# A change to a kernel

A Trainium2 kernel in Tile for eight cores. Each change is traced through the code before it is run; then its result is given, and at the end why.

## The inputs

From the reference program:

~~~python
kernel_name = 'mk_adj_resnorm_d2_adj_r2_90cfc2'
~~~

The reference program's inputs, by name, type and shape, before any split over the cores:

~~~text
x: bfloat16 [4096, 128]
adj: bfloat16 [4096, 4096]
L0_gnn_x2: bfloat16 [4096, 128]
L0_gnn_eps1: bfloat16 [1]
L0_gnn_eps2: bfloat16 [1]
L0_gnn_W1: bfloat16 [3, 128, 128]
L0_gnn_b1: bfloat16 [3, 128]
L0_gnn_W2: bfloat16 [3, 128, 128]
L0_gnn_b2: bfloat16 [3, 128]
L0_gnn_Wm: bfloat16 [128, 256]
L0_gnn_bm: bfloat16 [128]
L1_gnn_gcn_w: bfloat16 [128, 128]
L1_gnn_gcn_b: bfloat16 [128]
L1_gnn_ln_g: bfloat16 [128]
L1_gnn_ln_b: bfloat16 [128]
L1_gnn_w_in: bfloat16 [128, 512]
L1_gnn_conv_w: bfloat16 [256, 4]
L1_gnn_conv_b: bfloat16 [256]
L1_gnn_w_xp: bfloat16 [256, 40]
L1_gnn_w_dt: bfloat16 [8, 256]
L1_gnn_b_dt: bfloat16 [256]
L1_gnn_A_log: bfloat16 [256, 16]
L1_gnn_D_skip: bfloat16 [256]
L1_gnn_w_out: bfloat16 [256, 128]
~~~

## The kernel

This version passes the check below.

~~~python
from contextlib import ExitStack
import concourse.bass as bass
from concourse import mybir
from concourse.masks import make_identity
BF = mybir.dt.bfloat16
F32 = mybir.dt.float32
AF = mybir.ActivationFunctionType
ALU = mybir.AluOpType
GROUP = [list(range(8))]
N = 4096
KB = 32
NS = 2
W = 259
OD, EV = 2, 131
EPS = 1e-5
def input_shard_spec():
    return {}
def kernel(tc, ins, outs):
    nc = tc.nc
    out = outs[0]
    pid_s = nc.sync.partition_id()
    pid_v = nc.vector.partition_id()
    pid_g = nc.gpsimd.partition_id()
    ET = mybir.EngineType
    with (
        tc.tile_pool(name="cst", bufs=1) as cst,
        tc.tile_pool(name="big", bufs=1) as big,
        tc.tile_pool(name="wk", bufs=2) as wk,
        tc.tile_pool(name="ps", bufs=1, space=bass.MemoryType.PSUM) as ps,
        ExitStack() as late,
        tc.manual_schedule(engines={ET.PE, ET.Activation, ET.DVE, ET.Pool, ET.SP}),
    ):
        early = ExitStack()
        st1 = early.enter_context(tc.tile_pool(name="st1", bufs=1))
        ps1 = early.enter_context(tc.tile_pool(name="ps1", bufs=1, space=bass.MemoryType.PSUM))
        def mm(o, l, r, st=True, sp=True):
            nc.tensor.matmul(o, l, r, start=st, stop=sp)
        nc.scalar.preload_act_table_set("natural_log_exp_and_others")
        adj = ins["adj"]
        adj_v = adj[:, :].rearrange("(b p two) k -> b two p k", p=128, two=2)
        adj_n = [st1.tile([128, N], BF, name="adjn", bufs=4) for _ in range(2 * NS)]
        def load_adj(i, pieces):
            w = N // pieces
            for c in range(pieces):
                nc.sync.dma_start(
                    out=adj_n[i][:, c * w:(c + 1) * w],
                    in_=adj_v[bass.ds(pid_s + (i // 2) * 8, 1), i % 2, :, c * w:(c + 1) * w].rearrange("u p k -> (u p) k"),
                )
        xk = st1.tile([128, 16, 2, 128], BF, name="xk")
        x2k = st1.tile([128, 16, 2, 128], BF, name="x2k")
        halo = st1.tile([6, N], BF, name="halo")
        def load_x(t, name):
            v = ins[name][:, :].rearrange("(b p two) f -> p b two f", p=128, two=2)
            for c in range(2):
                nc.sync.dma_start(out=t[:, 8 * c:8 * c + 8], in_=v[:, 8 * c:8 * c + 8])
        load_adj(0, 4)
        load_x(xk, "x")
        load_adj(1, 4)
        load_x(x2k, "L0_gnn_x2")
        load_adj(2, 2)
        load_adj(3, 2)
        wrap = nc.sync.snap((pid_s * 256 + (N - 3)) % N)
        nc.sync.dma_start(out=halo[0:3, :], in_=adj[bass.ds(wrap, 3), :])
        nc.sync.dma_start(out=halo[3:6, :], in_=adj[bass.ds(pid_s * 256 + 2045, 3), :])
        ident = cst.tile([128, 128], BF, name="ident")
        make_identity(nc, ident[:])
        gd = nc.gpsimd.dma_start
        w_nat = cst.tile([128, 8, 128], BF, name="w_nat")
        for t, name in enumerate(("L0_gnn_W1", "L0_gnn_W2")):
            gd(out=w_nat[:, 3 * t:3 * t + 3, :], in_=ins[name][:, :, :].rearrange("l o f -> o l f"))
        gd(out=w_nat[:, 6:8, :], in_=ins["L0_gnn_Wm"][:, :].rearrange("o (t f) -> o t f", t=2))
        bcol_b = cst.tile([128, 9], BF, name="bcol_b")
        for t, name in enumerate(("L0_gnn_eps1", "L0_gnn_eps2")):
            gd(out=bcol_b[:, 6 + t:7 + t], in_=ins[name][:].rearrange("(u o) -> u o", u=1).to_broadcast([128, 1]))
        for t, name in enumerate(("L0_gnn_b1", "L0_gnn_b2")):
            gd(out=bcol_b[:, 3 * t:3 * t + 3], in_=ins[name][:, :].rearrange("l o -> o l"))
        bm_b = cst.tile([128, 128], BF, name="bm_b")
        gd(out=bm_b[:], in_=ins["L0_gnn_bm"][:].rearrange("(u o) -> u o", u=1).to_broadcast([128, 128]))
        gd(out=bcol_b[:, 8:9], in_=ins["L1_gnn_gcn_b"][:].rearrange("(p o) -> p o", o=1))
        OFF_CB, OFF_DT = 0, 256
        brow = cst.tile([128, 512], BF, name="brow")
        nc.vector.memset(brow[:], 0.0)
        w_xp = cst.tile([128, 2, 40], BF, name="w_xp")
        gd(out=w_xp[:], in_=ins["L1_gnn_w_xp"][:, :].rearrange("(a p) k -> p a k", p=128))
        w_in = cst.tile([128, 512], BF, name="w_in")
        gd(out=w_in[:], in_=ins["L1_gnn_w_in"][:, :])
        def late_weights():
            gd(out=cw_b[:], in_=ins["L1_gnn_conv_w"][:, :].rearrange("(a p) k -> p a k", p=128))
            gd(out=w_dt[:], in_=ins["L1_gnn_w_dt"][:, :])
            alog_v = ins["L1_gnn_A_log"][:, :].rearrange("(a c h d) n -> c (d n) a h", a=2, c=8, h=2)
            for a in range(2):
                gd(out=alog_b[:, 2 * a:2 * a + 2], in_=alog_v[bass.ds(pid_g, 1), :, a, :].rearrange("u p h -> (u p) h"))
            for o, name in ((OFF_CB, "L1_gnn_conv_b"), (OFF_DT, "L1_gnn_b_dt")):
                gd(out=brow[0:1, o:o + 256], in_=ins[name][:].rearrange("(u o) -> u o", u=1))
            gd(out=gcn_w[:], in_=ins["L1_gnn_gcn_w"][:, :])
            for t, name in enumerate(("L1_gnn_ln_g", "L1_gnn_ln_b")):
                gd(out=lng_b[:, t:t + 1], in_=ins[name][:].rearrange("(p o) -> p o", o=1))
            gd(out=dsk_b[:], in_=ins["L1_gnn_D_skip"][:].rearrange("(a p) -> p a", p=128))
            gd(out=w_out[:], in_=ins["L1_gnn_w_out"][:, :].rearrange("(a p) o -> p a o", p=128))
        cw_b = cst.tile([128, 2, 4], BF, name="cw_b")
        w_dt = cst.tile([8, 256], BF, name="w_dt")
        alog_b = cst.tile([128, 4], BF, name="alog_b")
        gcn_w = cst.tile([128, 128], BF, name="gcn_w")
        lng_b = cst.tile([128, 2], BF, name="lng_b")
        dsk_b = cst.tile([128, 2], BF, name="dsk_b")
        w_out = cst.tile([128, 2, 128], BF, name="w_out")
        ones = cst.tile([128, 256], BF, name="ones")
        nc.vector.memset(ones[:], 1.0)
        mean_m = cst.tile([128, 128], BF, name="mean_m")
        nc.vector.memset(mean_m[:], 1.0 / 128)
        eighth = cst.tile([128, 128], BF, name="eighth")
        nc.vector.memset(eighth[:], 0.125)
        epsc = cst.tile([128, 1], F32, name="epsc")
        nc.vector.memset(epsc[:], EPS)
        c40 = cst.tile([128, 1], F32, name="c40")
        nc.vector.memset(c40[:], 40.0)
        hmask = cst.tile([128, 8], F32, name="hmask")
        nc.vector.memset(hmask[:], 1.0)
        nc.vector.memset(hmask[:, 0:1], 0.0)
        states = [cst.tile([128, 2 + NS * 1024], BF, name=f"state{q}") for q in range(4)]
        for q in range(4):
            nc.vector.memset(states[q][:, 0:2], 0.0)
        cas = [cst.tile([128, 514], BF, name=f"cas{i}") for i in range(4)]
        for c in cas:
            nc.vector.memset(c[:, 0:1], 0.0)
            nc.vector.memset(c[:, 513:514], 0.0)
        xs_dt = [cst.tile([128, 8, 128], BF, name=f"xsdt{j}") for j in range(NS)]
        for t in xs_dt:
            nc.vector.memset(t[64:128].rearrange("p r m -> p (r m)"), 0.0)
        xs_du = [cst.tile([32, 8, 256], BF, name=f"xsdu{j}") for j in range(NS)]
        bcs = [cst.tile([128, 4, 8, 128], BF, name=f"bcs{j}") for j in range(NS)]
        hm = cst.tile([128, 1], F32, name="hm")
        cen_m = cst.tile([128, 128], BF, name="cen_m")
        w_t = cst.tile([128, 8, 128], BF, name="w_t")
        bcol = cst.tile([128, 9], F32, name="bcol")
        xb = cst.tile([128, NS, 2, 128], BF, name="xb")
        def setup_l0():
            nc.vector.tensor_copy(hm[:], hmask[:, bass.ds(pid_v, 1)])
            nc.vector.tensor_tensor(cen_m[:], ident[:], mean_m[:], ALU.subtract)
            pt = ps.tile([128, 8, 128], BF, name="pt", tag="c", bufs=2)
            for i in range(8):
                nc.tensor.transpose(pt[:, i, :], w_nat[:, i, :], ident[:])
            nc.scalar.copy(w_t[:], pt[:])
        def setup_cols():
            nc.vector.tensor_copy(bcol[:], bcol_b[:])
            nc.vector.tensor_scalar(bcol[:, 6:8], bcol[:, 6:8], 2.0, None, ALU.add)
        def setup_res():
            for j in range(NS):
                nc.vector.tensor_tensor(
                    xb[:, j], xk[:, bass.ds(pid_v + 8 * j, 1)].rearrange("p u two f -> p (u two) f"),
                    bm_b[:].unsqueeze(1).to_broadcast([128, 2, 128]), ALU.add)
        e0 = cst.tile([128, 4, 128], BF, name="e0")
        e1 = cst.tile([128, 4, 128], BF, name="e1")
        es = cst.tile([128, 4, 128], BF, name="es")
        rsel = cst.tile([128, 2, 4, 128], BF, name="rsel")
        a_sc = cst.tile([128, 4], F32, name="a_sc")
        mrow = cst.tile([128, W], BF, name="mrow")
        nc.vector.memset(mrow[:], 0.0)
        lnb_m = cst.tile([128, W], BF, name="lnb_m")
        lng = cst.tile([128, 2], F32, name="lng")
        dsk = cst.tile([128, 2], F32, name="dsk")
        cw = cst.tile([128, 2, 4], F32, name="cw")
        diag = cst.tile([128, 4, 2, 128], BF, name="diag")
        w_k = cst.tile([128, 4, 2, 128], BF, name="w_k")
        xdt_t = cst.tile([8, 2, 128], BF, name="xdt_t")
        w_c = cst.tile([128, 2, 256], BF, name="w_c")
        w_bc = cst.tile([128, 2, 2, 128], BF, name="w_bc")
        def setup_bc():
            for t in range(2):
                for a in range(2):
                    nc.gpsimd.tensor_copy(
                        w_bc[:, a, t, :].rearrange("p (d n) -> p d n", n=16),
                        w_xp[:, a, 8 + 16 * t:24 + 16 * t].unsqueeze(1).to_broadcast([128, 8, 16]),
                    )
        def setup_sel():
            for t, e in ((0, e0), (1, e1)):
                nc.gpsimd.tensor_copy(
                    e[:].rearrange("p (a h) (d n) -> p a (h d) n", a=2, n=16),
                    ident[:, 0:64].rearrange("p (a e c) -> p e a c", a=2, e=2)[:, t].unsqueeze(3).to_broadcast([128, 2, 16, 16]),
                )
            nc.gpsimd.tensor_add(es[:], e0[:], e1[:])
        def setup_diag():
            nc.gpsimd.tensor_copy(cw[:], cw_b[:])
            for k in range(4):
                for a in range(2):
                    nc.gpsimd.tensor_scalar(diag[:, k, a, :], ident[:], cw[:, a, k:k + 1], 0.0, ALU.mult, ALU.add)
        def setup_wk(k):
            pk = ps.tile([128, 2, 128], F32, name="pk", tag="c", bufs=2)
            for a in range(2):
                mm(pk[:, a, :], ones[:, 0:128], diag[:, k, a, :])
            nc.vector.tensor_tensor(w_k[:, k, :, :], pk[:], w_in[:, 0:256].rearrange("p (a c) -> p a c", a=2), ALU.mult)
        def setup_wc1():
            pt = ps.tile([8, 2, 128], BF, name="pt8", tag="c", bufs=2)
            for a in range(2):
                nc.tensor.transpose(pt[:, a, :], w_xp[:, a, 0:8], ident[:])
            nc.vector.tensor_copy(xdt_t[:], pt[:])
        def setup_wc2():
            pk = ps.tile([128, 2, 256], F32, name="pk2", tag="c", bufs=2)
            for a in range(2):
                mm(pk[:, a, :], xdt_t[:, a, :], w_dt[:])
            nc.scalar.copy(w_c[:], pk[:])
        def setup_rsel(t):
            pt = ps.tile([128, 4, 128], BF, name="pt", tag="g0")
            for q in range(4):
                nc.tensor.transpose(pt[:, q, :], (e0, e1)[t][:, q, :], ident[:])
            nc.scalar.copy(rsel[:, t, :, :], pt[:])
        def setup_a():
            nc.scalar.activation(a_sc[:], alog_b[:], AF.Exp)
            nc.vector.tensor_scalar(a_sc[:], a_sc[:], -1.0, None, ALU.mult)
            nc.vector.tensor_copy(lng[:], lng_b[:])
            nc.vector.tensor_copy(dsk[:], dsk_b[:])
            for c0, c1 in ((0, OD), (EV - 1, EV)):
                nc.vector.tensor_scalar(mrow[0:1, c0:c1], hm[0:1, :].to_broadcast([1, c1 - c0]), 1e30, -1e30, ALU.mult, ALU.add)
            nc.vector.tensor_copy(lnb_m[:], lng_b[:, 1:2].to_broadcast([128, W]))
            nc.vector.tensor_scalar(lnb_m[:, 0:OD], lnb_m[:, 0:OD], hm[:], None, ALU.mult)
            nc.vector.tensor_scalar(lnb_m[:, EV - 1:EV], lnb_m[:, EV - 1:EV], hm[:], None, ALU.mult)
        adj_t = big.tile([128, KB, NS * W], BF, name="adj_t")
        x_new = cst.tile([128, NS, 2, 128], BF, name="x_new")
        x_all = big.tile([128, 16, 2, 128], BF, name="x_all")
        g_ps = [ps.tile([128, W], F32, name=f"g{j}", tag=f"g{j}") for j in range(NS)]
        axs = [ps1.tile([128, 2, 128], F32, name="ax", tag="ax", bufs=2) for i in range(4)]
        def layer_norm(srcs, dsts):
            n = len(srcs)
            mv = wk.tile([128, n, 2], F32, name="mv")
            for i, src in enumerate(srcs):
                st = wk.tile([128, 6], F32, name="st")
                nc.vector.bn_stats(st[:], src)
                nc.vector.bn_aggr(mv[:, i, :], st[:])
            yield
            lv = wk.tile([128, n, 1], F32, name="lv")
            nc.scalar.activation(lv[:], mv[:, :, 1:2], AF.Ln, bias=epsc[:])
            nc.scalar.activation(lv[:], lv[:], AF.Exp, scale=-0.5)
            yield
            for i in range(n):
                nc.vector.tensor_scalar(dsts[i], srcs[i], mv[:, i, 0:1], lv[:, i, :], ALU.subtract, ALU.mult)
        def l1_products(i, j, r0=0, r1=8):
            for r in range(r0, r1):
                b, two = (i // 2) * 8 + r, i % 2
                mm(g_ps[j][:], x_all[:, b, two, :], adj_t[:, 2 * b + two, j * W:(j + 1) * W], i == 0 and r == 0, i == 3 and r == 7)
        def tcol(i):
            return (i // 2) * W + (EV, OD)[i % 2]
        def tr(i, b):
            pt = ps.tile([128, 8, 128], BF, name="pt", tag="t", bufs=2)
            for k in range(8):
                kb = b * 8 + k
                src = adj_n[i][:, (kb // 2) * 256:(kb // 2 + 1) * 256].rearrange("p (m two) -> p two m", two=2)[:, kb % 2, :]
                nc.tensor.transpose(pt[:, k, :], src, ident[:])
            dst = adj_t[:, b * 8:(b + 1) * 8, tcol(i):tcol(i) + 128]
            if b % 2:
                nc.scalar.copy(dst, pt[:])
            else:
                nc.vector.tensor_copy(dst, pt[:])
        def prod(i, g):
            t = g // 4
            for kb in range((g % 4) * 8, (g % 4) * 8 + 8):
                mm(axs[i][:, t, :], (xk, x2k)[t][:, kb // 2, kb % 2, :], adj_t[:, kb, tcol(i):tcol(i) + 128], kb == 0, kb == KB - 1)
        def l0_chain(i):
            j, two = i // 2, i % 2
            hs = []
            for t in range(2):
                h = wk.tile([128, 128], BF, name=f"h{t}", bufs=3)
                if t == 0:
                    nc.scalar.mul(h[:], axs[i][:, t, :], bcol[:, 6:7])
                else:
                    nc.vector.tensor_scalar(h[:], axs[i][:, t, :], bcol[:, 7:8], None, ALU.mult)
                hs.append(h)
            yield
            for l in range(3):
                for t in range(2):
                    pl = ps.tile([128, 128], F32, name="pl", tag="c", bufs=2)
                    mm(pl[:], w_t[:, 3 * t + l, :], hs[t][:])
                    h = wk.tile([128, 128], BF, name=f"h{t}", bufs=3)
                    if t == 0:
                        nc.scalar.activation(h[:], pl[:], AF.Relu, bias=bcol[:, 3 * t + l:3 * t + l + 1])
                    else:
                        nc.vector.tensor_scalar(h[:], pl[:], bcol[:, 3 * t + l:3 * t + l + 1], 0.0, ALU.add, ALU.max)
                    hs[t] = h
                yield
            pl = ps.tile([128, 128], F32, name="pl", tag="c", bufs=2)
            mm(pl[:], ident[:], xb[:, j, two, :], True, False)
            for t in range(2):
                mm(pl[:], hs[t][:], w_t[:, 6 + t, :], False, t == 1)
            yield from layer_norm([pl[:]], [x_new[:, j, two, :]])
            dst = x_all[:, j * 8:(j + 1) * 8, two, :]
            with tc.collective(replica_groups=GROUP, shared_outs=[dst], sems=1) as cc:
                (sem,) = cc.sems
                inc = cc.remote_dma_broadcast_einops(dst, x_new[:, j, two, :], remote_sem=sem, repeat="R p f -> S p R f")
                cc.wait_inc(sem, inc, acquire=[dst])
            yield
        def halo_cols():
            pt = ps.tile([128, KB, 6], BF, name="pth", tag="t", bufs=2)
            for kb in range(KB):
                src = halo[:, (kb // 2) * 256:(kb // 2 + 1) * 256].rearrange("p (m two) -> p two m", two=2)[:, kb % 2, :]
                nc.tensor.transpose(pt[:, kb, :], src, ident[0:6, 0:6])
            for j in range(NS):
                nc.vector.tensor_copy(adj_t[:, :, j * W:j * W + 1], pt[:, :, 3 * j:3 * j + 1])
                nc.vector.tensor_copy(adj_t[:, :, j * W + 1:j * W + 2], pt[:, :, 3 * j + 2:3 * j + 3])
                nc.vector.tensor_copy(adj_t[:, :, j * W + EV - 1:j * W + EV], pt[:, :, 3 * j + 1:3 * j + 2])
        late_weights()
        setup_sel()
        setup_bc()
        setup_diag()
        for b in range(4):
            tr(0, b)
        setup_l0()
        for g in range(4):
            prod(0, g)
        tr(1, 0)
        tr(1, 1)
        prod(1, 0)
        tr(1, 2)
        prod(1, 1)
        tr(1, 3)
        prod(1, 2)
        prod(1, 3)
        for g in range(4, 8):
            prod(0, g)
        setup_cols()
        c0, c1, c2, c3 = (l0_chain(i) for i in range(4))
        next(c0)
        for g in range(4):
            prod(1, 4 + g)
            tr(2, g)
            next(c0)
            if g == 1:
                setup_res()
        next(c1)
        prod(2, 0)
        next(c0)
        prod(2, 1)
        tr(3, 0)
        next(c1)
        next(c0)
        prod(2, 2)
        tr(3, 1)
        next(c1)
        prod(2, 3)
        prod(2, 4)
        tr(3, 2)
        next(c1)
        prod(2, 5)
        tr(3, 3)
        next(c1)
        prod(2, 6)
        next(c1)
        prod(2, 7)
        next(c1)
        next(c2)
        halo_cols()
        prod(3, 0)
        prod(3, 1)
        next(c2)
        prod(3, 2)
        next(c2)
        prod(3, 3)
        next(c2)
        prod(3, 4)
        next(c2)
        prod(3, 5)
        next(c2)
        prod(3, 6)
        next(c2)
        prod(3, 7)
        next(c3)
        l1_products(0, 0, 0, 4)
        next(c3)
        l1_products(0, 0, 4, 8)
        next(c3)
        l1_products(0, 1, 0, 4)
        next(c3)
        l1_products(0, 1, 4, 8)
        next(c3)
        l1_products(1, 0, 0, 4)
        next(c3)
        l1_products(1, 0, 4, 8)
        next(c3)
        l1_products(1, 1)
        for k in range(4):
            setup_wk(k)
        setup_wc1()
        setup_a()
        l1_products(2, 0)
        setup_wc2()
        l1_products(3, 0)
        early.close()
        sc = late.enter_context(tc.tile_pool(name="sc", bufs=2, reuse_waits="tile"))
        ps2 = late.enter_context(tc.tile_pool(name="ps2", bufs=1, space=bass.MemoryType.PSUM, reuse_waits="tile"))
        zg = cst.tile([128, NS, 2, 2, 128], BF, name="zg")
        skip = cst.tile([128, NS, 2, 2, 128], BF, name="skip")
        kept = {}
        def chain(j):
            def pst(shape, name, tag=None):
                return ps.tile(shape, F32, name=name, tag=tag or ("c", "t")[j], bufs=1 if tag else 2)
            gt = wk.tile([128, W], BF, name="gt")
            nc.scalar.copy(gt[:], g_ps[j][:])
            yield
            ph = pst([128, W], "ph")
            if j == 0:
                mm(ph[:], ones[:, 0:128], mrow[:], True, False)
            mm(ph[:], gcn_w[:], gt[:], j == 1, True)
            hr = wk.tile([128, W], BF, name="hr")
            nc.scalar.activation(hr[:], ph[:], AF.Relu, bias=bcol[:, 8:9])
            yield
            pc = pst([128, W], "pc")
            mm(pc[:], cen_m[:], hr[:])
            sq = wk.tile([128, W], BF, name="sq")
            nc.scalar.activation(sq[:], pc[:], AF.Square)
            yield
            pv = pst([128, W], "pv")
            mm(pv[:], mean_m[:], sq[:])
            rs = wk.tile([128, W], F32, name="rsw")
            nc.scalar.activation(rs[:], pv[:], AF.Ln, bias=epsc[:])
            nc.scalar.activation(rs[:], rs[:], AF.Exp, scale=-0.5)
            yield
            hn = wk.tile([128, W], BF, name="hn")
            nc.vector.tensor_tensor(hn[:], pc[:], rs[:], ALU.mult)
            h = wk.tile([128, W], BF, name="hln")
            if j == 0:
                nc.vector.scalar_tensor_tensor(h[:], hn[:], lng[:, 0:1], lnb_m[:], ALU.mult, ALU.add)
            else:
                nc.vector.tensor_scalar(h[:], hn[:], lng[:, 0:1], lng[:, 1:2], ALU.mult, ALU.add)
            yield
            taps = ((OD - 2, EV - 1, OD - 1, EV), (EV - 1, OD - 1, EV, OD))
            ev = wk.tile([128, 2, 256], F32, name="ev")
            u = wk.tile([128, 2, 2, 128], BF, name="u")
            uf = u[:].rearrange("p a e m -> p a (e m)")
            pxs = []
            for a in range(2):
                px = pst([128, 2, 128], "px")
                pxf = px[:].rearrange("p e m -> p (e m)")
                mm(pxf, brow[:, OFF_CB + a * 128:OFF_CB + (a + 1) * 128], ones[:, 0:256], True, False)
                for e in range(2):
                    for k in range(4):
                        mm(px[:, e, :], w_k[:, k, a, :], h[:, taps[e][k]:taps[e][k] + 128], False, e == 1 and k == 3)
                nc.vector.tensor_scalar(ev[:, a, :], pxf, -40.0, None, ALU.max)
                pxs.append(pxf)
            yield
            for a in range(2):
                nc.scalar.activation(ev[:, a, :], ev[:, a, :], AF.Exp, scale=-1.0)
            for a in range(2):
                nc.scalar.activation(ev[:, a, :], ev[:, a, :], AF.Ln, bias=1.0)
            for a in range(2):
                nc.scalar.activation(ev[:, a, :], ev[:, a, :], AF.Exp, scale=-1.0)
                nc.vector.tensor_tensor(uf[:, a, :], pxs[a], ev[:, a, :], ALU.mult)
            yield
            pd = pst([128, 2, 256], "pd")
            pbc = pst([128, 2, 256], "pbc")
            for o in range(2):
                mm(pd[:, o, :], brow[:, OFF_DT + o * 128:OFF_DT + (o + 1) * 128], ones[:, 0:256], True, False)
                for a in range(2):
                    mm(pd[:, o, :], w_c[:, a, o * 128:(o + 1) * 128], uf[:, a, :], False, a == 1)
            for t in range(2):
                for a in range(2):
                    mm(pbc[:, t, :], w_bc[:, a, t, :], uf[:, a, :], a == 0, a == 1)
            bcb = wk.tile([128, 4, 128], BF, name="bcb")
            nc.vector.tensor_copy(bcb[:], pbc[:].rearrange("p t (e m) -> p (t e) m", e=2))
            yield
            av = wk.tile([128, 2, 256], F32, name="av")
            nc.scalar.activation(av[:], pd[:], AF.Abs)
            nc.scalar.activation(av[:], av[:], AF.Exp, scale=-1.0)
            nc.scalar.activation(av[:], av[:], AF.Ln, bias=1.0)
            sdt = wk.tile([128, 2, 2, 128], BF, name="sdt")
            nc.vector.scalar_tensor_tensor(sdt[:].rearrange("p a e m -> p a (e m)"), pd[:], 0.0, av[:], ALU.max, ALU.add)
            sdu = wk.tile([128, 2, 2, 128], BF, name="sdu")
            nc.vector.tensor_tensor(sdu[:], sdt[:], u[:], ALU.mult)
            kept[j] = (h, u, bcb, sdu, sdt)
            yield
        def exchange(j):
            h, u, bcb, sdu, sdt = kept[j]
            dt_d, du_d = xs_dt[j][0:64, :, :], xs_du[j][:]
            b_d, c_d = bcs[j][:, 0:2], bcs[j][:, 2:4]
            with tc.collective(replica_groups=GROUP, shared_outs=[dt_d, du_d, b_d, c_d], sems=4) as cc:
                s0, s1, s2, s3 = cc.sems
                inc_b = cc.remote_dma_broadcast_einops(b_d, bcb[:, 0:2, :], remote_sem=s2, repeat="R p g m -> S p g R m")
                inc_t = cc.remote_dma_broadcast_einops(
                    dt_d, sdt[:].rearrange("p a e m -> p (a e) m"), remote_sem=s0,
                    rearrange="R (S c) g m -> S (g c) R m", sizes=dict(S=8))
                inc_u = cc.remote_dma_broadcast_einops(
                    du_d, sdu[:].rearrange("p a e m -> p a (e m)"), remote_sem=s1,
                    rearrange="R (S c) a f -> S (a c) R f", sizes=dict(S=8))
                inc_c = cc.remote_dma_broadcast_einops(c_d, bcb[:, 2:4, :], remote_sem=s3, repeat="R p g m -> S p g R m")
                cc.wait_inc(s0, inc_t, acquire=[dt_d])
                cc.wait_inc(s1, inc_u, acquire=[du_d])
                cc.wait_inc(s2, inc_b, acquire=[b_d])
                cc.wait_inc(s3, inc_c, acquire=[c_d])
        skz = cst.tile([128, NS, 2, 2, 128], BF, name="skz")
        def gate(j):
            h, u, bcb, sdu, sdt = kept[j]
            pz = ps.tile([128, 2, 2, 128], F32, name="pz", tag="c", bufs=2)
            for a in range(2):
                for e in range(2):
                    mm(pz[:, a, e, :], w_in[:, 256 + a * 128:384 + a * 128], h[:, (EV, OD)[e]:(EV, OD)[e] + 128])
            pzf = pz[:].rearrange("p a e m -> p a (e m)")
            ez = wk.tile([128, 2, 256], F32, name="ez")
            nc.scalar.activation(ez[:], pzf, AF.Relu, bias=c40[:])
            nc.scalar.activation(ez[:], ez[:], AF.Exp, scale=-1.0, bias=c40[:])
            yield
            nc.scalar.activation(ez[:], ez[:], AF.Ln, bias=1.0)
            nc.scalar.activation(ez[:], ez[:], AF.Exp, scale=-1.0)
            yield
            nc.vector.tensor_tensor(zg[:, j].rearrange("p a e m -> p a (e m)"), pzf, ez[:], ALU.mult)
            pr = wk.tile([128, 128], BF, name="pr")
            nc.gpsimd.tensor_tensor(pr[:], bcb[:, 0, :], bcb[:, 2, :], ALU.mult)
            for a in range(2):
                nc.scalar.mul(skip[:, j, a], u[:, a], dsk[:, a:a + 1])
            yield
            pcb = ps.tile([128, 128], F32, name="pcb", tag="c", bufs=2)
            mm(pcb[:], eighth[:], pr[:])
            yield
            tcb = wk.tile([128, 2, 128], BF, name="tcb")
            nc.vector.tensor_tensor(tcb[:], sdu[:, :, 0, :], pcb[:].unsqueeze(1).to_broadcast([128, 2, 128]), ALU.mult)
            yield
            nc.gpsimd.tensor_tensor(skip[:, j, :, 0, :], skip[:, j, :, 0, :], tcb[:], ALU.add)
            yield
            nc.vector.tensor_tensor(skz[:, j], skip[:, j], zg[:, j], ALU.mult)
            yield
        steps = [(j, hf, q) for j in range(NS) for hf in range(2) for q in range(4)]
        NST = len(steps)
        live = {}
        def s_dma(s):
            j, hf, q = steps[s]
            r0 = 4 * hf
            ur = sc.tile([128, 4, 2, 128], BF, name="ur", bufs=4)
            nc.sync.dma_start(
                out=ur[:].rearrange("p r e m -> p (r e m)"),
                in_=xs_du[j][8 * q:8 * q + 8, r0:r0 + 4, :].rearrange("p r f -> p (r f)").unsqueeze(1).to_broadcast([8, 16, 1024]))
            live[s] = dict(ur=ur)
        def s_exp(s):
            j, hf, q = steps[s]
            d = live[s]
            xf = xs_dt[j][:, 4 * hf:4 * hf + 4, :].rearrange("p r m -> p (r m)")
            pa = ps2.tile([128, 2, 512], F32, name="pa")
            mm(pa[:, 0, :], e0[:, q, :], xf)
            mm(pa[:, 1, :], e1[:, q, :], xf)
            psm = ps.tile([128, 512], F32, name="psm", tag="g0")
            mm(psm[:], es[:, q, :], xf)
            d["a01"] = sc.tile([128, 2, 512], BF, name="a01", bufs=3)
            nc.scalar.activation(d["a01"][:], pa[:], AF.Exp, scale=a_sc[:, q:q + 1])
            d["ap"] = sc.tile([128, 512], F32, name="ap", bufs=3)
            nc.scalar.activation(d["ap"][:], psm[:], AF.Exp, scale=a_sc[:, q:q + 1])
        def s_bb(s):
            j, hf, q = steps[s]
            d = live[s]
            d["bb"] = sc.tile([128, 2, 512], BF, name="bb", bufs=3)
            nc.vector.tensor_tensor(
                d["bb"][:].rearrange("p e (r m) -> p e r m", r=4), d["ur"][:].rearrange("p r e m -> p e r m"),
                bcs[j][:, 0:2, 4 * hf:4 * hf + 4, :], ALU.mult)
        def s_pool(s):
            j, hf, q = steps[s]
            d = live[s]
            d["w"] = sc.tile([128, 512], BF, name="w", bufs=3)
            (nc.vector if s == 0 else nc.gpsimd).tensor_tensor(d["w"][:], d["bb"][:, 0, :], d["a01"][:, 1, :], ALU.mult)
            nc.gpsimd.tensor_tensor(
                cas[q][:, 1:513], bcs[j][:, 2, 4 * hf:4 * hf + 4, :].rearrange("p r m -> p (r m)"), d["a01"][:, 0, :], ALU.mult)
        def s_beta(s):
            d = live[s]
            d["pb"] = ps.tile([128, 512], F32, name="pb", tag="t", bufs=2)
            mm(d["pb"][:], ident[:], d["bb"][:, 1, :], True, False)
            mm(d["pb"][:], ident[:], d["w"][:], False, True)
        def s_scan(s):
            j, hf, q = steps[s]
            d = live[s]
            st = states[q]
            o = (2 * j + hf) * 512
            init = 0.0 if o == 0 else st[:, o + 1:o + 2]
            nc.vector.tensor_tensor_scan(st[:, o + 2:o + 514], d["ap"][:], d["pb"][:], init, ALU.mult, ALU.add)
        def s_y(s):
            j, hf, q = steps[s]
            d = live[s]
            st = states[q]
            o = (2 * j + hf) * 512
            d["y1"] = sc.tile([128, 512], BF, name="y1")
            c1 = bcs[j][:, 3, 4 * hf:4 * hf + 4, :].rearrange("p r m -> p (r m)")
            nc.vector.tensor_tensor(d["y1"][:], c1, st[:, o + 2:o + 514], ALU.mult)
            d["y0"] = sc.tile([128, 514], BF, name="y0")
            nc.vector.tensor_tensor(d["y0"][:], cas[q][:], st[:, o:o + 514], ALU.mult)
        ys = {}
        def s_out(s):
            j, hf, q = steps[s]
            d = live.pop(s)
            if q == 0:
                live["yp"] = ps.tile([128, 512], F32, name="yp", tag="g1")
            yp = live["yp"]
            mm(yp[:], rsel[:, 1, q, :], d["y1"][:], q == 0, False)
            mm(yp[:], rsel[:, 0, q, :], d["y0"][:, 1:513], False, q == 3)
            if q == 3:
                if hf == 0:
                    ys[j] = sc.tile([64, 8, 128], BF, name="ys")
                nc.scalar.copy(ys[j][:, 4 * hf:4 * hf + 4, :].rearrange("p r m -> p (r m)"), yp[0:64, :])
        def finish(j):
            yr = sc.tile([128, 4, 128], BF, name="yr")
            with tc.collective(replica_groups=GROUP, shared_outs=[yr[:]], sems=1) as cc:
                (sem,) = cc.sems
                inc = cc.remote_dma_broadcast_einops(
                    yr[:], ys[j][:], remote_sem=sem, rearrange="R (g c) S m -> S (R c) g m", sizes=dict(g=4))
                cc.wait_inc(sem, inc, acquire=[yr[:]])
            yield
            yield
            def early_part(o, e):
                mm(o, ident[:], x_new[:, j, e, :], True, False)
                for a in range(2):
                    mm(o, skz[:, j, a, e, :], w_out[:, a, :], False, False)
            if j == 0:
                pt = ps.tile([128, 2, 128], F32, name="po", tag="c", bufs=2)
                po = [pt[:, e, :] for e in range(2)]
            else:
                po = [ps.tile([128, 128], F32, name=f"po{e}", tag="c", bufs=2)[:] for e in range(2)]
                for e in range(2):
                    early_part(po[e], e)
            yg = sc.tile([128, 2, 2, 128], BF, name="yg")
            nc.vector.tensor_tensor(yg[:], yr[:].rearrange("p (a e) m -> p a e m", e=2), zg[:, j], ALU.mult)
            yield
            for e in range(2):
                if j == 0:
                    early_part(po[e], e)
                for a in range(2):
                    mm(po[e], yg[:, a, e, :], w_out[:, a, :], False, a == 1)
            yield
            fo = sc.tile([128, 2, 128], BF, name="fo")
            yield from layer_norm(po, [fo[:, e, :] for e in range(2)])
            yield
            fa = sc.tile([128, 8, 256], BF, name="fa")
            with tc.collective(replica_groups=GROUP, shared_outs=[fa[:]], sems=1) as cc:
                (sem,) = cc.sems
                inc = cc.remote_dma_broadcast_einops(fa[:], fo[:].rearrange("p e f -> p (e f)"), remote_sem=sem, repeat="R p f -> S p R f")
                cc.wait_inc(sem, inc, acquire=[fa[:]])
            nc.scalar.dma_start(
                out=out[j * 2048:(j + 1) * 2048, :].rearrange("(r p two) f -> p r (two f)", p=128, two=2), in_=fa[:])
            yield
        c0, c1 = chain(0), chain(1)
        junk = ps2.tile([128, 2, 512], F32, name="junk", tag="pa")
        junks = [junk[:, 0, :]]
        def warm(n=1):
            for _ in range(n):
                mm(junks[-1], ident[:], adj_t[:, 0, 0:512])
        next(c0)
        l1_products(2, 1)
        next(c0)
        l1_products(3, 1)
        next(c0)
        next(c1)
        setup_rsel(0)
        next(c0)
        next(c1)
        setup_rsel(1)
        warm()
        next(c1)
        next(c0)
        next(c1)
        warm(2)
        for _ in range(3):
            next(c0)
            warm(2)
            next(c1)
            warm(2)
        next(c0)
        warm(4)
        exchange(0)
        next(c1)
        warm(4)
        def bg_gen():
            yield from gate(0)
            yield from gate(1)
        bg = bg_gen()
        fin = iter(())
        junks.append(ps.tile([128, 512], F32, name="junk2", tag="g1")[:])
        s_dma(0)
        s_dma(1)
        s_dma(2)
        s_exp(0)
        warm(2)
        s_exp(1)
        warm(6)
        s_bb(0)
        s_pool(0)
        s_bb(1)
        s_beta(0)
        warm(4)
        for s in range(NST):
            if s + 3 < NST:
                s_dma(s + 3)
            if s + 2 < NST:
                s_exp(s + 2)
            s_scan(s)
            if s + 2 < NST:
                s_bb(s + 2)
            s_y(s)
            if s + 1 < NST:
                s_pool(s + 1)
                s_beta(s + 1)
            s_out(s)
            if s == 0:
                for _ in c1:
                    pass
                exchange(1)
            next(bg, None)
            if s >= 8:
                next(fin, None)
            if s == 7:
                fin = finish(0)
        for _ in bg:
            pass
        for _ in fin:
            pass
        for _ in finish(1):
            pass
~~~

## The check

Each version is built for the chip and then run in the instruction-level simulator with its race detector on. The run must end, and the outputs must be finite and agree with the reference within bounds. A version can fail by a data race, a semaphore race, a deadlock, NaN or inf, wrong values, a read of memory that it has not written, or a refusal by the build. The simulator fills memory that was never written with NaN and refuses most reads of bytes that still belong to an earlier tile. Tile gives a tile its slot at its first write; tiles of one tag take their slots in the order in which the code first writes them, while other ready work may be reordered; a deadlock over slots is found when the kernel is built.

## Change 1, to the kernel above

~~~diff
--- before.py
+++ after.py
@@ -200,7 +200,7 @@
                 mm(pk[:, a, :], xdt_t[:, a, :], w_dt[:])
             nc.scalar.copy(w_c[:], pk[:])
         def setup_rsel(t):
-            pt = ps.tile([128, 4, 128], BF, name="pt", tag="g0")
+            pt = ps.tile([128, 4, 128], BF, name="pt", tag="t", bufs=2)
             for q in range(4):
                 nc.tensor.transpose(pt[:, q, :], (e0, e1)[t][:, q, :], ident[:])
             nc.scalar.copy(rsel[:, t, :, :], pt[:])
@@ -381,6 +381,8 @@
         setup_a()
         l1_products(2, 0)
         setup_wc2()
+        setup_rsel(0)
+        setup_rsel(1)
         l1_products(3, 0)
         early.close()
         sc = late.enter_context(tc.tile_pool(name="sc", bufs=2, reuse_waits="tile"))
@@ -459,6 +461,7 @@
             nc.scalar.activation(av[:], pd[:], AF.Abs)
             nc.scalar.activation(av[:], av[:], AF.Exp, scale=-1.0)
             nc.scalar.activation(av[:], av[:], AF.Ln, bias=1.0)
+            yield
             sdt = wk.tile([128, 2, 2, 128], BF, name="sdt")
             nc.vector.scalar_tensor_tensor(sdt[:].rearrange("p a e m -> p a (e m)"), pd[:], 0.0, av[:], ALU.max, ALU.add)
             sdu = wk.tile([128, 2, 2, 128], BF, name="sdu")
@@ -507,12 +510,14 @@
             pcb = ps.tile([128, 128], F32, name="pcb", tag="c", bufs=2)
             mm(pcb[:], eighth[:], pr[:])
             yield
+            cbs = wk.tile([128, 128], F32, name="cbs")
+            nc.scalar.copy(cbs[:], pcb[:])
+            yield
             tcb = wk.tile([128, 2, 128], BF, name="tcb")
-            nc.vector.tensor_tensor(tcb[:], sdu[:, :, 0, :], pcb[:].unsqueeze(1).to_broadcast([128, 2, 128]), ALU.mult)
-            yield
+            nc.gpsimd.tensor_tensor(tcb[:], sdu[:, :, 0, :], cbs[:].unsqueeze(1).to_broadcast([128, 2, 128]), ALU.mult)
             nc.gpsimd.tensor_tensor(skip[:, j, :, 0, :], skip[:, j, :, 0, :], tcb[:], ALU.add)
             yield
-            nc.vector.tensor_tensor(skz[:, j], skip[:, j], zg[:, j], ALU.mult)
+            nc.gpsimd.tensor_tensor(skz[:, j], skip[:, j], zg[:, j], ALU.mult)
             yield
         steps = [(j, hf, q) for j in range(NS) for hf in range(2) for q in range(4)]
         NST = len(steps)
@@ -634,30 +639,35 @@
             for _ in range(n):
                 mm(junks[-1], ident[:], adj_t[:, 0, 0:512])
         next(c0)
-        l1_products(2, 1)
-        next(c0)
-        l1_products(3, 1)
-        next(c0)
-        next(c1)
-        setup_rsel(0)
-        next(c0)
-        next(c1)
-        setup_rsel(1)
+        l1_products(2, 1, 0, 2)
+        next(c0)
+        l1_products(2, 1, 2, 6)
+        next(c0)
+        l1_products(2, 1, 6, 8)
+        l1_products(3, 1, 0, 2)
+        next(c0)
+        l1_products(3, 1, 2, 8)
+        next(c1)
+        next(c1)
+        next(c0)
         warm()
         next(c1)
-        next(c0)
+        next(c1)
+        next(c0)
+        warm(3)
+        next(c1)
+        next(c0)
+        warm(3)
+        next(c0)
+        next(c1)
+        next(c0)
+        warm(3)
+        next(c0)
+        exchange(0)
+        next(c1)
+        warm(3)
         next(c1)
         warm(2)
-        for _ in range(3):
-            next(c0)
-            warm(2)
-            next(c1)
-            warm(2)
-        next(c0)
-        warm(4)
-        exchange(0)
-        next(c1)
-        warm(4)
         def bg_gen():
             yield from gate(0)
             yield from gate(1)
@@ -670,12 +680,13 @@
         s_exp(0)
         warm(2)
         s_exp(1)
-        warm(6)
+        next(c1)
+        warm(4)
         s_bb(0)
         s_pool(0)
         s_bb(1)
         s_beta(0)
-        warm(4)
+        warm(3)
         for s in range(NST):
             if s + 3 < NST:
                 s_dma(s + 3)
~~~

### Trace

1. The diff, hunk by hunk.
 - `setup_rsel`: PSUM tag `g0` becomes `t` with `bufs=2`; the tile stays [128,4,128] BF.
 - Both `setup_rsel` calls move up, between `setup_wc2()` and `l1_products(3, 0)`.
 - `chain`: one more `yield` between the `av` activations and `sdt`/`sdu`/`kept`.
 - `gate`: new `wk` tile `cbs` [128,128] F32; ScalarE copies `pcb` to it. `tcb` and `skz` move from VectorE to GpSimd, and one yield moves.
 - Driver: `l1_products(2,1)` and `(3,1)` are split in pieces, the `c0`/`c1` steps are reordered and `warm` counts change; `exchange(0)` stays after `c0`.
 - Before the loop: one `next(c1)` after `s_exp(1)`; `warm` shrinks.

2. `setup_rsel` in tag `t`. The tile is 4*128*2 = 1024 B, inside one 2 KiB bank. Earlier `t` tiles are the `tr` tiles and `pth`, whose last readers are copies issued before. The two new tiles are read by `nc.scalar.copy(rsel[:, t, :, :], pt[:])`, after which chain 1's `ph` takes a slot. `e0` and `e1` come from `setup_sel()`, called long before, and `ident` earlier still. Does `g0` lose an order it relied on? Its next tile is `psm` in `s_exp(0)`; `g_ps[0]` is last read by `nc.scalar.copy(gt[:], g_ps[j][:])` in step 1 of `c0`. That closes it. PSUM banks total: `c` 2, `t` 2, `g0`, `g1`, then `ax` 2 or `pa` 2, which is 8 as before.

3. Yield count of `chain`: 1 gt, 2 hr, 3 sq, 4 rs, 5 h, 6 px/ev, 7 uf, 8 pd/pbc/bcb, 9 av, 10 sdt/sdu/`kept`. Is `kept[0]` set before `exchange(0)` reads it? The `c0` nexts are: one before `l1_products(2,1,0,2)`, then three among the pieces (2, 3, 4), one before `warm()` (5), one after it (6), one after the first `warm(3)` (7), two around a `next(c1)` (8 and 9), and one after the third `warm(3)` (10). The tenth runs immediately before `exchange(0)`, so `kept[0]` exists.

4. `c1`: two nexts after `l1_products(3, 1, 2, 8)` (1, 2), two after `warm()` (3, 4), then 5, 6, then 7 after `exchange(0)` and 8 after `warm(3)`. The new `next(c1)` after `s_exp(1)` is 9. In trip s = 0, `for _ in c1: pass` runs 10, sets `kept[1]` and ends; `exchange(1)` follows. Gate 1 reads `kept[1]` only at s = 7.

5. The split products. For (2,1): r 0-2, 2-6, 6-8; for (3,1): 0-2, 2-8. Every r occurs once, `start` stays at i = 0, r = 0 and `stop` at i = 3, r = 7. Matmuls of chain 0 between them write tag `c`, another bank, so no `first_mm` clears the open group. The Trainium skill's PSUM page bounds that clearing to the bank that holds the output. `g_ps[1]` is read by `c1` step 1 after the last piece.

6. Tag `c` for chain 0: ph B, pc A, pv B, px0 B, px1 A, pd B, pbc A. `pc` is last read by `hn` in step 5, before px0 is written; px0 and px1 are read in step 7, before pd and pbc. `pd` now lives to step 10, but nothing takes tag `c` until `gate(0)` writes `pz` at s = 0, after step 10. No cycle.

7. Tag `t` for chain 1: likewise pd B and pbc A at step 8. `pb` of `s_beta(0)` needs a slot: pbc A is free after `bcb`. `s_beta(1)` at s = 0 comes before step 10, which still reads `pd`. Does this lock? `s_scan(0)` is issued before `s_beta(1)` and frees `pb(0)`, so A can serve. Were B demanded, the PE would wait for `sdt`. That instruction needs `av`, already issued on ScalarE before the loop, and follows scan(0), bb(2) and y(0) on VectorE; none of those waits for `s_beta(1)`. So there is no cycle either way. The new yield does not lengthen pd's life across `s_beta(1)`: before the change, the reads of `pd` also sat in the `for _ in c1` of trip 0.

8. `junk` on `pa`. All `warm` calls up to `junks.append` write `junk[:, 0, :]`, 512 F32, one bank. `s_exp(0)` then takes the single `pa` slot, and later warms go to `junk2` on `g1`. `g_ps[1]` was released in `c1` step 1. `yp` takes `g1` at `s_out(0)`, after `warm(3)`. No warm touches a replaced tile.

9. `gate` yields: 1 ez, 2 Ln/Exp, 3 zg/pr/skip, 4 pcb, 5 cbs, 6 tcb and add, 7 skz: seven, as before. Gate 0 spans s = 0..6, gate 1 s = 7..13. `finish(0)` is advanced from s = 8: collective at 8, idle at 9, `yg` at 10, `early_part` at 11. `skz[:, 0]` is issued at s = 6, before the PE reads it. `finish(1)` follows bg's end.

10. Tag `c` in the loop: pz0 A, pcb0 B, pz1 A (s = 7), pcb1 B (s = 10), po first written at s = 11. pz1's last read is zg at s = 9, so po gets A. pcb1 is read by the `cbs` copy at s = 11, ahead of `next(fin)`. `finish(1)`'s po0 and po1 come after. No slot waits on a later reader.

11. Operand legality. Per the Trainium skill's PSUM page GpSimd cannot touch PSUM; `tcb` now reads `cbs`, an SBUF tile, with `sdu` and writes `tcb`, both SBUF. `skz`, `skip` and `zg` are `cst` tiles. The ScalarE copy from PSUM to F32 SBUF is allowed. Broadcast of `cbs` is on a free dim, partitions stay in dim 0. Values: `cbs` keeps F32, so `tcb` matches the earlier product up to rounding.

12. Ordering on GpSimd. `zg[:, j]` is written by VectorE and `skip` by ScalarE; all are tracked tiles, so Tile places the waits. The pair `tcb` then add runs back to back on Pool, with the same partitions per core and a tracked dependency. `cbs` has two slots and two uses, so no reuse. Does Pool sit behind something that needs it? `tcb` waits for ScalarE, which waits for the s-3 matmul; neither needs a later Pool instruction.

13. Space. `cst` sums to about 80320 B with 32 B padding, `big` 41344, `wk` 31296 + 1024 for `cbs` = 32320, `st1` 57344 (4*8192 + 3*8192). Total 211328 against about 212,800: about 1,500 B left. `sc` is smaller than `st1`. It fits, although any unseen scratch of that size would change this.

14. Collectives: `exchange` and `finish` bodies are unaltered and run in the same order (exchange 0, exchange 1, finish 0, finish 1) on every core. The `c1` steps after `exchange(0)` use no data from it, and every core sends its part before its waits. The sends do not depend on later work of a peer.

15. Weighing: step counts, slots and operand rules all close. The riskiest new access is the GpSimd `tcb` product; it closes on `nc.scalar.copy(cbs[:], pcb[:])`, which puts the PSUM value in SBUF. The remaining doubt is the roughly 1,500 B of headroom. The forecast is a pass.

Verdict before the run: it passes the check (chance of passing: 87 in 100).

### Result

The version passed the check.

## Why change 1 passed

A near version deadlocked:

~~~text
concourse.bass_interp.DeadlockException: Deadlock detected!
Tile pt_995 (needed by I-996, InstMatmult from kernel.py::205) is waiting for a slot of tag 'g0' of pool 'ps' (bufs=1); all of that tag's slots are held by g0_241.
If the tiles on a line above must be live at the same time, raise bufs= for their tag or give some of them another tag.
Core 0, ins I-997, InstMatmult from kernel.py::205 deadlocked waiting for instruction I-996, InstMatmult from kernel.py::205 to start in instruction I-997
Core 0, ins I-998, InstMatmult from kernel.py::205 deadlocked waiting for instruction I-996, InstMatmult from kernel.py::205 to start in instruction I-998
[cut]
~~~

From that version to this one:

~~~diff
--- before.py
+++ after.py
@@ -201,5 +201,5 @@
             nc.scalar.copy(w_c[:], pk[:])
         def setup_rsel(t):
-            pt = ps.tile([128, 4, 128], BF, name="pt", tag="g0")
+            pt = ps.tile([128, 4, 128], BF, name="pt", tag="t", bufs=2)
             for q in range(4):
                 nc.tensor.transpose(pt[:, q, :], (e0, e1)[t][:, q, :], ident[:])
~~~

The easiest place to break is the earlier `setup_rsel(0)` and `setup_rsel(1)`, now between `setup_wc2()` and `l1_products(3, 0)`. At that point `g_ps[0]` holds the only `g0` buffer: `l1_products(2, 0)` has written it and `l1_products(3, 0)` has yet to finish its sum. Its last reader is `nc.scalar.copy(gt[:], g_ps[j][:])`, in the first step of `chain(0)`.

The near version kept `tag="g0"` in the helper. Its message says that `pt_995`, needed by I-996, waits for a slot of `g0` with bufs=1 held by `g0_241`, which is `g_ps[0]`: `name=f"g{j}"` gives that name to no other tile; I-997 and I-998 wait for I-996 to start. The rest is cut, but the code closes the cycle. The transposes stand on the TensorE queue ahead of the products, the copy needs those products, and the slot needs the copy.

`tag="t", bufs=2` breaks it. By then that tag's users, the `tr` tiles and `pth`, have all their reading copies issued, and the two new tiles are freed by `nc.scalar.copy(rsel[:, t, :, :], pt[:])`. None of this waits for a later product.

The unchanged kernel could use `g0` because it called `setup_rsel` after `chain(0)` had copied `g_ps[0]`. The rule comes from the message and the code: a slot must be freed by work that does not stand behind its next user.

On a chip. No chip run of this version is shown, and a pass in the simulator leaves that open.

The trace in hindsight. The forecast was right. Step 2 decided it: it shows that the `t` slots come free, since the last readers of the earlier tiles are issued before. It asks only whether `g0` loses an order, and does not say that the early place would lock with `g0`; the near run shows that.

Step 12 is false if "the s-3 matmul" is an offset: the `pcb` matmul is issued at s = 3 for gate 0 and s = 10 for gate 1, two trips before `tcb`, at s = 5 and s = 12. Its conclusion stands.

Recounting agrees with 10 steps of `c0`, the `c1` counts, seven gate yields, eight PSUM banks and 211328 B. Step 13 rests on an assumed padding and on no unseen scratch; the pass settles that the pools fit.

To carry over. When a setup helper that borrows the PSUM tag of a live accumulator is moved earlier, check that the accumulator's last reader comes before the new place; if TensorE's order is fixed, as by `tc.manual_schedule` here, and it must still finish that sum behind the helper, a single-slot tag locks.
